# A change to a kernel

A Trainium2 kernel in raw Bass. Each change is traced through the code before it is run; then its result is given, and at the end why.

## The inputs

From the reference program:

~~~python
kernel_name = 'mk_gnn_preln_d2_gnn_r8_2c0e8a'
~~~

The reference program's inputs, by name, type and shape:

~~~text
x: float32 [3750, 256]
src: int32 [63750]
dst: int32 [63750]
edge_type_8: int32 [63750]
L0_gnn_conv_weights: float32 [8, 4, 256, 64]
L0_gnn_attn_l: float32 [8, 4, 64]
L0_gnn_attn_r: float32 [8, 4, 64]
L0_gnn_h_bias: float32 [256]
L1_gnn_W_in: float32 [256, 256]
L1_gnn_b_in: float32 [256]
L1_gnn_W_agg: float32 [3, 256, 256]
L1_gnn_W_self: float32 [3, 256, 256]
L1_gnn_b_hid: float32 [3, 256]
L1_gnn_W_out: float32 [256, 256]
L1_gnn_b_out: float32 [256]
~~~

## The kernel

This version passes the check below. Parts that the changes do not touch are left out, as marked.

~~~python
import concourse.bass as bass
from concourse import mybir
from collections import namedtuple
from contextlib import ExitStack, nullcontext
FP32 = mybir.dt.float32
BF16 = mybir.dt.bfloat16
F16 = mybir.dt.float16
I16 = mybir.dt.int16
I32 = mybir.dt.int32
ALU = mybir.AluOpType
ACT = mybir.ActivationFunctionType
AX = mybir.AxisListType
P = 128
N, E, F, R, H, D = 3750, 63750, 256, 8, 4, 64
# ... lines 15 to 17 left out
NC = 8
# ... lines 19 to 22 left out
U, G = 12, 3
QT = 4
NQT = U // QT
UH = U * H
TB = U * G
ADDED = U
TURNS = -(-E // (P * TB))
TURNS_SORTED = -(-(E + ADDED * N) // (P * TB))
SUBS = TURNS * G
CT, CR = 7, 4
T = CT * P
# ... lines 34 to 40 left out
WK, CQ = 16, 512
NQ = P // WK
NREAL = -(-N // WK)
NTW = NBLK * P // WK
W1, W2 = NREAL - 2 * SUBS, 2
# ... lines 46 to 54 left out
CHUNK_END = (6, 11, 17, 23, 28, 34, 40, SUBS - 1)
RM = H * (2 * U + U + 1)
MW = 3 * P
KB = 5
WLEN = 9600
Build = namedtuple("Build", "free pair evicted")
class Chain:
    def __init__(self, eng, sem, before=0):
        self.eng, self.sem, self.before, self.n = eng, sem, before, 0
    def link(self, ins):
        ins.then_inc(self.sem, 1)
        self.n += 1
        self.eng.wait_ge(self.sem, self.before + self.n)
def gnn_kernel(nc, x, src, dst, etype, conv_w, attn_l, attn_r, h_bias, w_in, b_in, w_agg, w_self,
               b_hid, w_out, b_out, out):
    ctx = ExitStack()
    with ctx:
# ... lines 72 to 74 left out
        def sb(name, shape, dt=FP32):
            return gat.enter_context(nc.sbuf_tensor(name, shape, dt))
# ... lines 77 to 85 left out
        passed = nc.alloc_semaphore("passed")
        s_ga = [nc.alloc_semaphore(f"rows_gathered{g}") for g in range(G * NQT)]
# ... lines 88 to 102 left out
        dst_tab = dram("dst_tab", [CT, P, P], I16)
        mask_tab = dram("mask_tab", [CT, P, MW])
# ... lines 105 to 110 left out
        flags_i = kept("flags_i", [1, 4], I32)
# ... lines 112 to 115 left out
        fidx_i = sb("fidx_i", [P, T + U], I32)
# ... lines 117 to 120 left out
        base_i = sb("base_i", [1, NS], I32)
        idx_ring = sb("idx_ring", [P, TB], I32)
        io_i = sb("io_i", [P, P + 1], I32)
# ... lines 124 to 129 left out
        wlr = sb("wlr", [P, K2, 2 * RH])
        eps_c = sb("eps_c", [P, 1])
        stats = sb("stats", [P, 2, 4, 6])
        mv = sb("mv", [P, 2, 4, 2])
        std = sb("std", [P, 2, 4])
# ... lines 135 to 141 stand in the diff
        lo_i = sb("lo_i", [1, NWIN], I32)
        past_i = sb("past_i", [1, NTW + 1], I32)
        code = side[:, 0:512].bitcast(F16).rearrange("p (s n) -> p s n", s=RING)
        other = side[:, 512:2560].bitcast(F16).rearrange("p (s n) -> p s n", s=RING)
        counts = side[:, 2560:3072].bitcast(F16).rearrange("p (s n) -> p s n", s=2)
        held = {}
        def turns_of(eng):
            return eng.value_load(turns_i[0:1, 0:1], min_val=TURNS, max_val=TURNS_SORTED)
        starts_held = []
        def tile_starts(dve, first, many):
# ... lines 152 to 155 left out
            return [dve.snap(r, min_val=0, max_val=T - DEPTH) for r in regs]
        built = Build(*[nc.alloc_semaphore(a) for a in ("pair_free", "pair_ready", "window_evicted")])
        s_rel = nc.alloc_semaphore("codes_shifted")
        s_stored = [nc.alloc_semaphore(f"window_stored{i}") for i in range(2)]
# ... lines 160 to 164 left out
        def window_dve(dve, w, par, k, lo):
            dve.wait_ge(s_rel, w + 1)
            dve.wait_ge(built.free, w * DEPTH + DEPTH)
            for j in range(DEPTH):
                s = par * DEPTH + j
# ... lines 170 to 179 left out
        def window_act(act, w, par, seq, bank):
            act.wait_ge(built.free, w * DEPTH + (DEPTH + RING))
            act.wait_ge(s_stored[par], seq * 16 + 16)
            act.activation(counts[:, par, :], PS[:, bank, :], ACT.Copy).then_inc(built.evicted, 1)
        def window_sp(sp, w, par):
            sp.wait_ge(built.evicted, w + 3)
            if not isinstance(w, int):
                sp.sem_inc(passed, 1)
            sp.dma_start(a_tab[bass.ds(w * P, P), :], counts[:, par, :]).then_inc(s_stored[par], 16)
        def when(eng, flag):
            if flag is None:
                return nullcontext()
            return eng.If(eng.value_load(flags_i[0:1, flag:flag + 1], min_val=0, max_val=1) > 0)
# ... lines 193 to 200 left out
        def wait_past(eng, s, count):
            if not isinstance(count, int) or count > 0:
                eng.wait_ge(s, count)
# ... lines 204 to 218 left out
        with nc.Block() as block:
# ... lines 220 to 240 left out
            def _(pool):
# ... lines 242 to 245 left out
                for a, v in zip((key, dstm, srcr, typr), (N - 1, -1, PADSRC, 0)):
                    pool.memset(a[:, CR:CT, :], float(v)).then_inc(s_tail, 1)
                pool.memset(fidx_i[:, CR * P:T + U], 0).then_inc(s_tail, 1)
                pool.memset(col_t[:, CR * P:T], -1.0).then_inc(s_tail, 1)
                pool.memset(code_t[:, CR * P:T], 0.0).then_inc(s_tail, 1)
                pool.memset(typ_t[:, CR * P:T], 0.0).then_inc(s_tail, 1)
                pool.memset(dstloc[:, CR * P:T], -1.0).then_inc(s_tail, 1)
                at = 0
                for c, end in enumerate(CHUNK_END):
                    pool.memset(thr[0:1, at:end + 1], float(c * CW)).then_inc(s_tail, 1)
                    at = end + 1
                pool.wait_ge(s_tail, 9 + NC)
            @block.vector
            def _(dve):
                for v, buf in zip((N - 1, -1, PADSRC, 0), raw):
                    dve.memset(buf[:, 3:CR, :], v).then_inc(s_pad, 1)
# ... lines 262 to 272 left out
                for buf, to in zip(raw, (key, dstm, srcr, typr)):
                    dve.tensor_copy(to[:, 0:CR, :], buf[:, 0:CR, :]).then_inc(s_cv, 1)
# ... lines 275 to 277 left out
        def tile_ends(flag=None):
            s_fc, s_tp, s_br = sem("ends_picked"), sem("ends_turned"), sem("ends_rowed")
            with nc.Block() as block:
                @block.vector
                def _(dve):
                    with when(dve, flag):
# ... lines 284 to 290 left out
                        dve.sem_inc(passed, 1)
# ... lines 292 to 340 left out
        def sort_edges(flag, key_array, other_array):
# ... lines 342 to 356 left out
            with nc.Block() as block:
# ... lines 358 to 374 left out
                def _(pool):
                    with when(pool, flag):
                        pool.iota(entry_i, pattern=[[1, SW]], base=0, channel_multiplier=SW).then_inc(s_e, 1)
                        with pool.Fori(0, SW // 4) as i:
                            for s in range(4):
                                pool.wait_ge(s_cp, i * 8 + 2 * s + 2)
                                pool.sem_inc(s_is, 1)
# ... lines 382 to 386 left out
                        pool.sem_inc(s_sd, 1)
# ... lines 388 to 396 left out
                def _(dve):
                    with when(dve, flag):
# ... lines 399 to 427 left out
                        dve.sem_inc(passed, 1)
                        with dve.Fori(0, N) as v:
# ... lines 430 to 439 left out
                            dve.sem_inc(passed, 1)
# ... lines 441 to 467 left out
        def tile_tables(c0, c1, flag=None):
            nc_ = c1 - c0
            cut_at = (c1 - c0) * P
            s_f, s_tt, s_te, s_mk, s_ms, s_bb = (sem("rows_made"), sem("rows_turned"), sem("tiles_made"),
# ... lines 472 to 475 left out
            with nc.Block() as block:
                @block.vector
                def _(dve):
                    with when(dve, flag):
# ... lines 480 to 498 left out
                        for i, to in enumerate((typ_t, dstloc, fidx_i, code_t, col_t)):
# ... lines 500 to 504 left out
                            at = c0 * P
                            while at < c1 * P:
# ... lines 507 to 521 left out
                                at = end
                @block.tensor
                def _(pe):
                    with when(pe, flag):
# ... lines 526 to 534 left out
                def _(pool):
                    with when(pool, flag):
                        m = mk_all[:, 0:nc_, :, :]
                        k = scaled[:, 0:nc_, :]
                        c = Chain(pool, s_mk)
# ... lines 540 to 547 left out
                def _(sp):
                    with when(sp, flag):
                        sp.wait_ge(s_mk, 6)
                        sp.dma_start(mask_tab[c0:c1, :, :].rearrange("c p n -> p c n"),
                                     mk_all[:, 0:nc_, :, :].rearrange("p c m j -> p c (m j)")).then_inc(s_ms, 16)
                        sp.dma_start(dst_tab[c0:c1, :, :].rearrange("c p j -> p c j"), dst16[:, 0:nc_, :]
                                     ).then_inc(s_ms, 16)
# ... lines 555 to 561 stand in the diff
                        for i in range(2)]
        hi, lo, many, upto, none, over = [stg[0:1, 5200 + 256 * i:5200 + 256 * i + NTW] for i in range(6)]
        csx = stg[0:1, 6800:6800 + NS * (U + 1)].rearrange("p (s t) -> p s t", s=NS)
        cbx = stg[0:1, 7800:7800 + NS * U].rearrange("p (s t) -> p s t", s=NS)
        cnx = work[0:1, 8192:8192 + NS * U].rearrange("p (s t) -> p s t", s=NS)
        subs_of = lambda a: a[0:1, 0:NS * U].rearrange("p (s t) -> p s t", s=NS)
        DUP = 14
        with nc.Block() as block:
            @block.vector
            def _(dve):
                dve.memset(x_all[:, NBLK - 1:32, :], 0.0).then_inc(s_xz, 1)
                c = Chain(dve, s_w)
                starts = win_f[:, 0:NTW].unsqueeze(1).to_broadcast([P, CT, NTW])
                first, last = small[:, 51:51 + CT], small[:, 4:4 + CT]
                c.link(dve.tensor_scalar(last, key[:, :, P - 1], float(NQ), None, ALU.mult))
                c.link(dve.tensor_tensor(ended, last.unsqueeze(2).to_broadcast([P, CT, NTW]), starts, ALU.is_lt))
                c.link(dve.tensor_scalar(first, key[:, :, 0], float(NQ), -float(P), ALU.mult, ALU.add))
                c.link(dve.tensor_tensor(begun, first.unsqueeze(2).to_broadcast([P, CT, NTW]), starts, ALU.is_lt))
                c.link(dve.memset(none, 0.0))
                same_t = stg[0:1, 8704:8704 + 512]
                c.link(dve.memset(small[0:1, 29:31], 0.0))
                at = 0
                while at < T - DUP:
                    size = min(512, T - DUP - at)
                    c.link(dve.tensor_tensor(same_t[:, 0:size], base_r[0:1, at + DUP:at + DUP + size],
                                             base_r[0:1, at:at + size], ALU.is_equal))
                    for k, upper in enumerate((TILES, TILES_SORTED)):
                        size_k = min(size, upper - DUP - at)
                        if size_k > 0:
                            c.link(dve.tensor_reduce(small[0:1, 34:35], same_t[:, 0:size_k], AX.X, ALU.add))
                            c.link(dve.tensor_tensor(small[0:1, 29 + k:30 + k], small[0:1, 29 + k:30 + k],
                                                     small[0:1, 34:35], ALU.add))
                    at += size
                c.link(dve.scalar_tensor_tensor(small[0:1, 29:30], small[0:1, 30:31], small[0:1, 26:27],
                                                small[0:1, 29:30], ALU.mult, ALU.add))
                dve.wait_ge(s_wc, 1)
                c.link(dve.tensor_scalar(hi, PS[0:1, 6, 0:NTW], small[0:1, 27:28], 1.0, ALU.min, ALU.max))
                c.link(dve.scalar_tensor_tensor(lo, hi, -1.0, PS[0:1, 5, 0:NTW], ALU.add, ALU.min))
                c.link(dve.tensor_tensor(many, hi, lo, ALU.subtract))
                c.link(dve.tensor_tensor_scan(upto, many, none, 0.0, ALU.add, ALU.add))
                c.link(dve.tensor_scalar(over, many, float(DEPTH), None, ALU.is_gt))
                c.link(dve.tensor_reduce(small[0:1, 30:31], over, AX.X, ALU.add))
                c.link(dve.tensor_tensor(small[0:1, 29:30], small[0:1, 29:30], small[0:1, 30:31], ALU.add))
                c.link(dve.tensor_scalar(flags_i[0:1, 1:2], small[0:1, 29:30], 0.0, None, ALU.is_gt))
# ... lines 606 to 608 left out
                c.link(dve.tensor_copy(past_i[:, 1:NTW + 1], upto))
                spots = TURNS_SORTED
                row = stg[0:1, 8704:8704 + spots]
                below = stg[0:1, 8768:8768 + (NC - 1) * spots].rearrange("p (c j) -> p c j", c=NC - 1)
                c.link(dve.tensor_copy(row, base_i[0:1, 0:spots * G:G]))
                c.link(dve.tensor_scalar(small[0:1, 36:36 + NC - 1], iota_w[0:1, 1:NC], float(CW), None, ALU.mult))
                c.link(dve.tensor_tensor(
                    below, row.unsqueeze(1).to_broadcast([1, NC - 1, spots]),
                    small[0:1, 36:36 + NC - 1].unsqueeze(2).to_broadcast([1, NC - 1, spots]), ALU.is_lt))
                c.link(dve.tensor_reduce(small[0:1, 44:44 + NC - 1], below, AX.X, ALU.add))
# ... lines 619 to 627 stand in the diff
                for c in range(CT):
                    pe.matmul(PS[0:1, 5, 0:NTW], ones[:, 0:1], ended[:, c, :], start=(c == 0), stop=(c == CT - 1))
                pe.wait_ge(s_w, 4)
                for c in range(CT):
                    mm = pe.matmul(PS[0:1, 6, 0:NTW], ones[:, 0:1], begun[:, c, :], start=(c == 0),
                                   stop=(c == CT - 1))
# ... lines 634 to 652 left out
            def _(sp):
# ... lines 654 to 665 left out
                at = 0
                for a, n in ((csx, U + 1), (cbx, U), (cnx, U)):
                    for h in range(H):
                        sp.dma_start(rm_tab[:, at:at + n].unsqueeze(0), a).then_inc(s_rw, 16)
                        at += n
                sp.wait_ge(s_rw, 16 * 3 * H)
# ... lines 672 to 674 left out
        def ln_stats(dve, rows, c, slot, stats_done, var_ready):
# ... lines 676 to 678 left out
            dve.sem_inc(passed, 1)
# ... lines 680 to 692 left out
        with nc.Block() as block:
            @block.vector
            def _(dve):
# ... lines 696 to 702 left out
                def step(c, slot, first, last):
                    if not last:
                        ln_stats(dve, x_rows(c + 1), c + 1, 1 - slot, s_bs, s_vr)
                    if not first:
                        wait_past(dve, s_tp, c - 1)
                    ln_finish(dve, x_rows(c), c, slot, s_sd, s_rs, s_hn, hN[:, slot, :, :])
                    if not isinstance(c, int) or c > 1:
                        keep(c - 2, slot)
# ... lines 711 to 732 left out
            def _(act):
# ... lines 734 to 736 left out
                def step(c, slot, first, last):
                    if not last:
                        roots(c + 1, 1 - slot)
                    act.wait_ge(s_tp, c + 1)
                    if not first:
                        wait_past(act, s_el, c - 1)
                    act.sem_inc(passed, 1)
                    banks = PS[:, 2 * slot:2 * slot + 2, :]
                    act.activation(hTs[:, slot, :, :], banks, ACT.Relu).then_inc(s_ht, 1)
                    act.activation(hT[:, :, bass.ds(c * CW, CW)], banks, ACT.Relu).then_inc(s_ht, 1)
# ... lines 747 to 749 left out
            def _(pe):
# ... lines 751 to 759 left out
                def step(c, slot, first, last):
                    pe.wait_ge(s_hn, c * 4 + 4)
                    if not first:
                        wait_past(pe, s_ht, 2 * (c - 1))
                    for b in range(4):
                        for k in range(K2):
                            mm = pe.transpose(PS[:, 2 * slot + k, b * P:(b + 1) * P],
                                              hN[:, slot, b, k * P:(k + 1) * P], ident[:, :])
                    mm.then_inc(s_tp, 1)
                    if not first:
                        halves(c - 1, 1 - slot)
# ... lines 771 to 773 left out
            def _(sp):
# ... lines 775 to 781 left out
                sp.wait_ge(s_et, 16 * NC)
# ... lines 783 to 823 left out
        by_head = lambda a: a.rearrange("p (h t) -> p h t", h=H)
# ... lines 825 to 828 left out
        (s_ix, s_gat, s_sa, s_sd, s_oh, s_db, s_ew, s_oT, s_er, s_sel, s_mk, s_c1, s_v, s_c2, s_r, s_c3, s_cd, s_c4,
# ... lines 830 to 839 left out
        def settle(eng, i):
            if not isinstance(i, int):
                eng.sem_inc(passed, 1)
        def num(i, j, per, plus):
            return i * (G * per) + (j * per + plus)
        def after(i, j, d):
            return i + (j + d) // G, (j + d) % G
        def window_no(i, j, k):
            return num(i, j, W2, W1 + k)
        def window_pair(i, j, k):
            return (W1 + k) % 2, num(i, j, 1, (W1 + k) // 2)
        def inside(i, j):
# ... lines 852 to 859 stand in the diff
            return upto
# ... lines 861 to 883 stand in the diff
                for slot in range(2):
                    pool.wait_ge(s_fs[slot], 16 * 2 * NBLK)
                pool.wait_ge(s_pr, 16)
                def gather(s, sem_, idx):
# ... lines 888 to 913 stand in the diff
                for slot in range(2):
                    act.sem_inc(s_stored[slot], 16)
                w = 0
                for b in range(NBLK):
                    for cc in range(4):
# ... lines 919 to 924 left out
                        act.copy(fout[:, slot, :, F:FE],
                                 elr[:, b, 0, 2 * cc * H:(2 * cc + 2) * H].rearrange("p (r h) -> p r h", r=2)
# ... lines 927 to 933 left out
                def weigh(i, j):
# ... lines 935 to 937 left out
                    act.activation(fac[:, 0:H], fac_x[:, 0:H], ACT.Exp).then_inc(s_fx, 1)
                def scale(i, j, q, half):
                    for u in range(half * QT // 2, (half + 1) * QT // 2):
                        s = j * U + q * QT + u
                        for h in range(H):
# ... lines 943 to 946 left out
                def index(i, j, q):
                    act.wait_ge(s_gat, num(i, j, NQT, q + 1 + NQT))
                    act.sem_inc(passed, 1)
                    t = (j * NQT + q) * QT
                    act.copy(idx_ring[:, t:t + QT], fidx_i[:, bass.ds(num(i, j, U, G * U + q * QT), QT)]).then_inc(s_ix, 1)
# ... lines 952 to 955 left out
                def step(i, j, last=False):
                    nxt = after(i, j, 1)
                    for half in range(2):
                        scale(i, j, 2, half)
                    if not isinstance(i, int):
                        for q in range(NQT):
                            index(i, j, q)
                    if not last:
                        act.wait_ge(s_rs, num(i, j, 2, 2))
                        weigh(*nxt)
                    keep(i, j)
                    for k in range(W2):
                        if not last:
                            if k == 0:
                                act.wait_ge(s_ex, num(*nxt, 1, 2))
                            scale(*nxt, 1, k)
                        window_act(act, window_no(i, j, k), *window_pair(i, j, k), BBS[0])
# ... lines 973 to 989 left out
                def part(c):
                    first = c == 0
                    if not first:
                        turned(c - 1)
                    if c < NC:
# ... lines 995 to 1004 stand in the diff
                        scale(0, 0, 1, half)
                walk(act, step, part, begin)
            @block.tensor
            def _(pe):
# ... lines 1009 to 1022 left out
                def er_of(i, j):
                    pe.wait_ge(s_oT, num(i, j, 1, 1))
                    pe.wait_ge(s_ew, num(i, j, 16, 16))
                    pe.wait_ge(s_sel, num(i, j, 1, 1))
                    settle(pe, i)
# ... lines 1028 to 1060 left out
                def quarter_sum(i, j, q):
                    pe.wait_ge(s_oh, num(i, j, NQT, q + 1))
                    if q:
                        pe.wait_ge(s_sa, num(i, j, NQT - 1, q))
# ... lines 1065 to 1073 left out
                    mm.then_inc(s_gat, 1)
                def step(i, j, last=False):
                    nxt, then = after(i, j, 1), after(i, j, 2)
                    if not last:
                        turn_scores(*nxt)
                    quarter_sum(i, j, 0)
                    if not last:
                        turn_ends(*nxt)
                    quarter_sum(i, j, 1)
                    if not last:
                        turn_carries(*nxt)
                    old_row(i, j)
                    quarter_sum(i, j, 2)
                    pe.wait_ge(s_rs, num(i, j, 2, 2))
                    settle(pe, i)
                    pe.matmul(PS[0:1, OUTS[j], 0:EXT], ones[0:1, 0:1], carried[:, 0:EXT], start=False, stop=True,
                              skip_group_check=True).then_inc(s_grp, 1)
                    if not last:
                        turn_back(*nxt)
                    if inside(*then):
                        er_of(*then)
                    for k in range(W2):
                        w = window_no(i, j, k)
                        window_pe(pe, w, window_pair(i, j, k)[0], BBS[0], w + 2)
                def part(c):
                    if c == 0:
                        return
                    d = c - 1
                    pe.wait_ge(s_hn, 4 * d + 4)
                    pe.wait_ge(s_tb, d + 1)
                    for b in range(4):
                        for k in range(K2):
                            mm = pe.transpose(BOUND[:, k, b * P:(b + 1) * P], hn[:, b, k * P:(k + 1) * P], ident[:, :])
                    mm.then_inc(s_t2, 1)
                    pe.wait_ge(s_ht, d + 1)
                    pe.wait_ge(s_w, 16 * 4)
                    for f in range(K2):
                        for k in range(K2):
                            mm = pe.matmul(BOUND[:, f, :], win[:, k, f * P:(f + 1) * P], k2(mid)[:, k, :],
                                           start=(k == 0), stop=(k == K2 - 1))
                    mm.then_inc(s_wi, 1)
                    pe.wait_ge(s_h0, 4 * d + 4)
                    for b in range(4):
                        for k in range(K2):
                            mm = pe.matmul(BOUND[:, b // 2, (b % 2) * F:(b % 2 + 1) * F],
# ... lines 1119 to 1125 stand in the diff
                    turn_ends(0, 0)
                    turn_carries(0, 0).then_inc(s_cd, 1)
                    turn_back(0, 0)
                pe.wait_ge(s_fe, 2 * 4 * NBLK)
                walk(pe, step, part, begin)
            @block.vector
            def _(dve):
# ... lines 1133 to 1139 left out
                dve.sem_inc(built.free, RING)
                dve.sem_inc(built.pair, 1)
                dve.sem_inc(built.evicted, 2)
                dve.sem_inc(s_gat, NQT)
                for s in (s_er, s_sel, s_ex, s_grp):
                    dve.sem_inc(s, 1)
                dve.sem_inc(s_ev, G)
                dve.sem_inc(s_in, 1)
# ... lines 1148 to 1156 left out
                def make_turned(i, j):
                    dve.wait_ge(s_db, num(i, j, 16, 16))
# ... lines 1159 to 1174 left out
                def score(i, j):
                    for q in range(NQT):
                        dve.wait_ge(s_ga[j * NQT + q], i * (16 * QT) + 16 * QT)
# ... lines 1178 to 1183 left out
                def scan(i, j):
                    dve.wait_ge(s_v, num(i, j, 1, 1))
                    dve.wait_ge(s_mk, num(i, j, 80, 80))
# ... lines 1187 to 1207 left out
                def bring(i, j):
                    dve.wait_ge(s_fx, num(i, j, 1, 1))
                    dve.wait_ge(s_grp, num(i, j, 1, 1))
                    dve.tensor_tensor(carried[:, 0:F].rearrange("p (h d) -> p h d", h=H),
                                      ROW_PS[:, 0:F].rearrange("p (h d) -> p h d", h=H),
                                      fac[:, 0:H].unsqueeze(2).to_broadcast([1, H, D]), ALU.mult).then_inc(s_rs, 1)
                    dve.tensor_tensor(carried[:, F:EXT], ROW_PS[:, F:EXT], fac[:, 0:H], ALU.mult).then_inc(s_rs, 1)
# ... lines 1215 to 1223 left out
                def onehots(i, j, q):
                    dve.wait_ge(s_gat, num(i, j, NQT, q + 1))
# ... lines 1226 to 1235 left out
                def step(i, j, last=False):
                    nxt, then = after(i, j, 1), after(i, j, 2)
                    if not isinstance(i, int):
                        dve.tensor_copy(dcol[:, j:j + 1], dsel[:, bass.ds(num(i, j, 1, 0), 1)]).then_inc(s_dc, 1)
                    if not last:
                        score(*nxt)
                    onehots(i, j, NQT - 1)
                    if not last:
                        scan(*nxt)
                    if inside(*then):
                        make_turned(*then)
                    w = window_no(i, j, 0)
                    los = tile_starts(dve, w, W2)
                    shift_codes(dve, w, los)
                    if not last:
                        carry(*nxt)
                        onehots(*nxt, 0)
                        shift(*nxt, now=(i, j))
                        onehots(*nxt, 1)
                    else:
                        dve.wait_ge(s_cd, num(*nxt, 1, 1))
                        bring(i, j)
                    window_dve(dve, w, window_pair(i, j, 0)[0], 0, los[0])
                    if not last:
                        scale(*nxt)
                    window_dve(dve, window_no(i, j, 1), window_pair(i, j, 1)[0], 1, los[1])
                    if inside(*then):
                        select(*then)
                def part(c):
                    if c == NC:
                        return
                    xc = xb[c % 2]
                    dve.wait_ge(s_xl[c % 2], 32 * (c // 2) + 32)
                    dve.wait_ge(s_hl, 16 * c + 16)
                    k = Chain(dve, s_x1, X1_STEPS * c)
                    k.link(dve.tensor_scalar(rden[:, :, :], hin[:, :, F:EXT], 0.5, None, ALU.max))
                    k.link(dve.reciprocal(rden[:, :, :], rden[:, :, :]))
                    heads = hin[:, :, 0:F].rearrange("p b (h d) -> p b h d", h=H)
                    k.link(dve.tensor_tensor(heads, heads, rden[:, :, 0:H].unsqueeze(3).to_broadcast([P, 4, H, D]), ALU.mult))
                    k.link(dve.tensor_tensor(b4(xc), b4(xc), hb_b[:, :].unsqueeze(1).to_broadcast([P, 4, F]), ALU.add))
                    k.link(dve.tensor_tensor(b4(xc), b4(xc), hin[:, :, 0:F], ALU.add))
                    rows = lambda b: b4(xc)[:, b, :]
                    ln_stats(dve, rows, c, 0, s_bs, s_vr)
                    wait_past(dve, s_t2, c)
                    ln_finish(dve, rows, c, 0, s_sd2, s_rs2, s_hn, hn)
# ... lines 1281 to 1287 stand in the diff
                    score(0, 0)
                    scan(0, 0)
                    carry(0, 0, first=True)
                    shift(0, 0)
                    onehots(0, 0, 0)
                    onehots(0, 0, 1)
                    scale(0, 0)
                walk(dve, step, part, begin)
            @block.sync
            def _(sp):
# ... lines 1298 to 1300 left out
                sp.dma_start(a_tab[NREAL * P:NTW * P, :].rearrange("(w p) c -> p w c", p=P),
                             outs[:, 0:1, 0:CQ // 2].bitcast(F16).to_broadcast([P, NTW - NREAL, CQ])).then_inc(s_hz, 16)
                sp.dma_start(feat_tab[PADSRC * R:PADSRC * R + 1, :], pad_row[:, :]).then_inc(s_pr, 16)
                def load_x(c):
                    xc = b4(xb[c % 2])
                    if c == NC - 1:
# ... lines 1307 to 1313 left out
                for w in range(W1):
                    window_sp(sp, w, w % 2)
                sp.wait_ge(s_hz, 32)
                sp.sem_inc(s_hs, 16 * G)
                sp.sem_inc(s_tb, 1)
                sp.sem_inc(s_st, 16)
# ... lines 1320 to 1323 left out
                def load_dst(i, j):
                    wait_past(sp, s_oT, num(i, j, 1, 0))
                    settle(sp, i)
                    sp.dma_start(dst_b, dst_tab.rearrange("(o c) p j -> o (c p j)", o=1)[
                        :, bass.ds(num(i, j, U * P, 0), U * P)].to_broadcast([P, U * P])).then_inc(s_db, 16)
                def load_er(i, j):
                    sp.wait_ge(s_er, num(i, j, 1, 1))
                    settle(sp, i)
                    sp.dma_start(er_win[:, :], er_tab[bass.ds(base_of(i, j), P), :]).then_inc(s_ew, 16)
                def load_masks(i, j):
                    wait_past(sp, s_c4, num(i, j, 1, 0))
                    settle(sp, i)
                    rows = mask_tab.rearrange("c p n -> (c p) n")
                    for h in range(H):
                        sp.dma_start(mk[h * U:(h + 1) * U, :], rows[bass.ds(num(i, j, U, 0), U), :]).then_inc(s_mk, 16)
                    sp.dma_start(rm[:, :], rm_tab[bass.ds(num(i, j, 1, 0), 1), :]).then_inc(s_mk, 16)
                def store_group(i, j):
                    sp.wait_ge(s_ev, num(i, j, 1, 4))
                    settle(sp, i)
                    sp.wait_ge(s_hs, num(i, j, 16, 16 * G))
                    settle(sp, i)
                    sp.dma_start(h_tab[bass.ds(base_of(i, j), P), :], outs[:, j, :]).then_inc(s_hs, 16)
                def store_windows(i, j):
                    for k in range(W2):
                        window_sp(sp, window_no(i, j, k), window_pair(i, j, k)[0])
                def load_h(c, stores):
                    sp.wait_ge(s_hs, stores)
                    settle(sp, stores)
                    wait_past(sp, s_x1, X1_STEPS * c)
                    sp.dma_start(hin[:, :, :], h_rows[c, :, :, :]).then_inc(s_hl, 16)
                def store_part(c):
                    if c < NC:
                        sp.wait_ge(s_xb, c + 1)
                        sp.dma_start(x1_rows[c, :, :, :], b4(xb[c % 2])).then_inc(s_sx, 16)
                    if c > 0:
                        sp.wait_ge(s_tb, c + 1)
                        sp.dma_start(y_rows[c - 1, :, :, :], b4(mid)).then_inc(s_st, 16)
                def reload(c):
                    if c + 2 < NC:
                        sp.wait_ge(s_sx, 16 * c + 16)
                        load_x(c + 2)
                def finished():
                    sp.wait_ge(s_sx, 16 * NC)
                    sp.wait_ge(s_st, 16 * NC + 16)
                load_masks(0, 0)
# ... lines 1369 to 1371 left out
                for to, w in ((wag, w_agg), (wse, w_self)):
                    sp.dma_start(to.rearrange("p l k n -> p (l k) n"),
                                 w.rearrange("l (k p) n -> p (l k) n", p=P)).then_inc(s_w, 16)
                for j in range(2):
# ... lines 1376 to 1429 stand in the diff
        REAL = NTW
        past_held = {}
        def pairs_of(eng, w):
            if eng.engine not in past_held:
                past_held[eng.engine] = [eng.alloc_register(f"pairs{j}") for j in range(2)]
            eng.load(past_held[eng.engine], past_i[0:1, bass.ds(w, 2)])
            return [eng.snap(eng.snap(r) & 2047, min_val=0, max_val=T + NTW) for r in past_held[eng.engine]]
        def ring_slot(buf, p):
            return buf[:, bass.ds(p & (RING - 1), 1), :].rearrange("p o n -> p (o n)")
        with nc.Block() as block:
            @block.vector
            def _(dve):
                with when(dve, 1):
                    dve.sem_inc(s_rt, 1)
                    dve.sem_inc(again.free, RING)
                    dve.sem_inc(again.evicted, 1)
                    with dve.Fori(0, REAL) as w:
                        first, upto = pairs_of(dve, w)
                        lo = dve.value_load(lo_i[0:1, bass.ds(w, 1)], min_val=0, max_val=T - 1)
                        with dve.Fori(first, upto) as p:
                            t = (p - first + lo).with_bounds(min_val=0, max_val=T - 1)
# ... lines 1451 to 1460 left out
            def _(pe):
                with when(pe, 1):
                    with pe.Fori(0, REAL) as w:
                        first, upto = pairs_of(pe, w)
# ... lines 1465 to 1474 left out
                        pe.sem_inc(passed, 1)
            @block.scalar
            def _(act):
                with when(act, 1):
                    with act.Fori(0, REAL) as w:
                        upto = pairs_of(act, w)[1]
                        act.wait_ge(again.free, upto + RING)
# ... lines 1482 to 1484 left out
            def _(sp):
                with when(sp, 1):
                    sp.sem_inc(s_as, 16)
                    sp.sem_inc(s_rs, 16)
# ... lines 1489 to 1526 left out
        with nc.Block() as block:
            @block.sync
            def _(sp):
# ... lines 1530 to 1547 left out
                sp.sem_inc(s_rf, 1)
                sp.sem_inc(s_rg, 1)
                for ug in range(NU):
# ... lines 1551 to 1562 left out
                    with sp.If(flag > 0):
                        with sp.Fori(0, NBLK) as kb:
                            sp.wait_ge(s_rf, kb + (NBLK * ug + 1))
                            if ug < NQ:
                                sp.sem_inc(passed, 1)
# ... lines 1568 to 1570 left out
            def _(act):
                for j in range(PARTS):
                    act.wait_ge(s_yl[j % 2], 16 * (j // 2) + 16)
                    part = y_sb[0][:, j * KB:(j + 1) * KB, :, :]
                    act.activation(part[:, :, 0, :], rows_in[:, j % 2, :, :], ACT.Copy).then_inc(s_yh, 1)
                    act.wait_ge(s_yr, j + 1)
                    act.activation(part[:, :, 1, :], rows_in[:, j % 2, :, :], ACT.Copy).then_inc(s_ym, 1)
                for ug in range(NU):
# ... lines 1579 to 1590 left out
                    else:
                        act.wait_ge(s_tf, ug + 1)
                        last = rows_in[:, u % 2, :, :]
# ... lines 1594 to 1596 left out
                        else:
                            act.dma_start(out[u * CQ:u * CQ + P, :], last[:, 0, :]).then_inc(s_ot[u % 2], 16)
                            act.dma_start(out[u * CQ + P:N, :], last[0:N - u * CQ - P, 1, :]).then_inc(s_ot[u % 2], 16)
# ... lines 1600 to 1676 left out
            def _(dve):
                flag = dve.value_load(flags_i[0:1, 1:2], min_val=0, max_val=1)
                def count_part(ug, part):
# ... lines 1680 to 1687 left out
                    if part:
                        add = dve.tensor_tensor(dsum[:, 0:n], dsum[:, 0:n], dpart[:, 0:n], ALU.add)
                        add.then_inc(s_rv, 1)
                        dve.wait_ge(s_rv, ug * (PARTS + 1) + part)
                    if part == PARTS - 1:
                        with dve.If(flag > 0):
                            with dve.Fori(0, NBLK) as kb:
                                dve.wait_ge(s_rl, kb * 16 + (NBLK * ug * 16 + 16))
                                dve.sem_inc(passed, 1)
                                dve.tensor_tensor(dsum[:, 0:n], dsum[:, 0:n], r_sb[:, 0:n], ALU.add).then_inc(s_rg, 1)
                                dve.wait_ge(s_rg, kb + (NBLK * ug + 2))
                                dve.sem_inc(passed, 1)
                        dve.sem_inc(s_da, 1)
                for j in range(PARTS):
                    part = y_sb[0][:, j * KB:(j + 1) * KB, :, :]
                    raw = rows_in[:, j % 2, :, :]
                    dve.wait_ge(s_yh, j + 1)
                    dve.tensor_tensor(raw, raw, part[:, :, 0, :], ALU.subtract).then_inc(s_yr, 1)
                    dve.wait_ge(s_ym, j + 1)
                    dve.tensor_tensor(part[:, :, 2, :], raw, part[:, :, 1, :], ALU.subtract).then_inc(s_y0, 1)
# ... lines 1708 to 1758 left out
~~~

## The check

Each version is built for the chip and then run in the instruction-level simulator with its race detector on. The run must end, and the outputs must be finite and agree with the reference within bounds. A version can fail by a data race, a semaphore race, a deadlock, NaN or inf, wrong values, a read of memory that it has not written, or a refusal by the build. The simulator fills memory that was never written with NaN and refuses most reads of bytes that still belong to an earlier tile.

## Change 1, to the kernel above

~~~diff
--- before.py
+++ after.py
@@ -135,7 +135,7 @@
         rstd = sb("rstd", [P, 2, 4])
         small = sb("small", [P, 64])
         turns_i = sb("turns_i", [1, 1], I32)
-        cuts_i = sb("cuts_i", [1, NC + 1], I32)
+        late_i, early_i = sb("late_i", [1, NC + 1], I32), sb("early_i", [1, NC], I32)
         thr = sb("thr", [1, SUBS])
         win_f = sb("win_f", [P, NWIN])
         rel = sb("rel", [P, 8, DEPTH])
@@ -555,7 +555,7 @@
                         sp.wait_ge(s_ms, 32)
                         sp.sem_inc(passed, 1)
         tile_tables(0, CR)
-        tile_tables(CR, CT, 2)
+        tile_tables(CR, CT)
         s_w, s_wc, s_ws, s_ri, s_rw, s_xz = (sem("window_steps"), sem("windows_counted"), sem("window_sums"),
                                              sem("row_masks"), sem("row_masks_stored"), sem("x_zeroed"))
         ended, begun = [stg[:, 1792 + i * CT * NTW:1792 + (i + 1) * CT * NTW].rearrange("p (c w) -> p c w", c=CT)
@@ -619,9 +619,15 @@
                 c.link(dve.tensor_scalar(small[0:1, 26:27], small[0:1, 26:27], float(TURNS), None, ALU.add))
                 c.link(dve.tensor_scalar(small[0:1, 44:44 + NC - 1], small[0:1, 44:44 + NC - 1], small[0:1, 26:27],
                                          None, ALU.min))
-                c.link(dve.memset(cuts_i[0:1, 0:1], 0))
-                c.link(dve.tensor_copy(cuts_i[0:1, 1:NC], small[0:1, 44:44 + NC - 1]))
-                c.link(dve.tensor_copy(cuts_i[0:1, NC:NC + 1], turns_i[0:1, 0:1]))
+                c.link(dve.tensor_scalar(small[0:1, 36:36 + NC - 1], small[0:1, 44:44 + NC - 1], 1.0,
+                                         small[0:1, 26:27], ALU.add, ALU.min))
+                c.link(dve.memset(late_i[0:1, 0:1], 0))
+                c.link(dve.tensor_copy(late_i[0:1, 1:NC], small[0:1, 36:36 + NC - 1]))
+                c.link(dve.tensor_copy(late_i[0:1, NC:NC + 1], turns_i[0:1, 0:1]))
+                c.link(dve.tensor_tensor(small[0:1, 45:44 + NC - 1], small[0:1, 45:44 + NC - 1],
+                                         small[0:1, 36:36 + NC - 2], ALU.max))
+                c.link(dve.tensor_copy(early_i[0:1, 0:NC - 1], small[0:1, 44:44 + NC - 1]))
+                c.link(dve.tensor_copy(early_i[0:1, NC - 1:NC], turns_i[0:1, 0:1]))
             @block.tensor
             def _(pe):
                 pe.wait_ge(s_w, 2)
@@ -852,8 +858,8 @@
             return not isinstance(i, int) or i * G + j < SUBS
         X1_STEPS = 5
         s_xl = [sem(f"x_loaded{i}") for i in range(2)]
-        def chunk(eng, c, turn):
-            past, upto = [eng.value_load(cuts_i[0:1, c + j:c + j + 1], min_val=0, max_val=TURNS_SORTED) for j in range(2)]
+        def chunk(eng, past_at, upto_at, turn):
+            past, upto = [eng.value_load(a, min_val=0, max_val=TURNS_SORTED) for a in (past_at, upto_at)]
             with eng.If(upto - past > 0):
                 with eng.Fori(past, upto) as i:
                     turn(i)
@@ -861,23 +867,14 @@
         def at(s):
             return s // G, s % G
         def walk(eng, step, part, begin):
-            with when(eng, 3):
-                begin(False)
-                for s in range(SUBS):
-                    step(s // G, s % G, last=(s == SUBS - 1))
-                    if s - 1 in CHUNK_END:
-                        part(CHUNK_END.index(s - 1))
-                part(NC - 1)
-                part(NC)
-            with when(eng, 2):
-                def turn(i):
-                    for j in range(G):
-                        step(i, j)
-                begin(True)
-                for c in range(NC):
-                    chunk(eng, c, turn)
-                    part(c)
-                part(NC)
+            def turn(i):
+                for j in range(G):
+                    step(i, j)
+            begin()
+            for c in range(NC):
+                chunk(eng, late_i[0:1, c:c + 1], late_i[0:1, c + 1:c + 2], turn)
+                part(c)
+            part(NC)
         with nc.Block() as block:
             @block.gpsimd
             def _(pool):
@@ -888,26 +885,17 @@
                     pool.indirect_dma_start(
                         out=ring[:, s, 0:FE], out_offset=None, in_=feat_tab[:, :],
                         in_offset=bass.IndirectOffsetOnAxis(ap=idx, axis=0)).then_inc(sem_, 16)
-                with when(pool, 3):
-                    for s in range(SUBS):
-                        i, j = at(s)
-                        for q in range(NQT):
-                            if s >= G:
-                                pool.wait_ge(s_gat, num(i, j, NQT, q + 1 - (G - 1) * NQT))
-                            for u in range(q * QT, (q + 1) * QT):
-                                gather(j * U + u, s_ga[j * NQT + q], fidx_i[:, s * U + u:s * U + u + 1])
-                with when(pool, 2):
-                    n = turns_of(pool)
-                    def gathers(i, j):
-                        for q in range(NQT):
-                            pool.wait_ge(s_ix, num(i, j, NQT, q + 1))
-                            settle(pool, i)
-                            for u in range(j * U + q * QT, j * U + (q + 1) * QT):
-                                gather(u, s_ga[j * NQT + q], idx_ring[:, u:u + 1])
-                    with pool.Fori(0, n) as i:
-                        for j in range(G):
-                            gathers(i, j)
-                    gathers(n, 0)
+                n = turns_of(pool)
+                def gathers(i, j):
+                    for q in range(NQT):
+                        pool.wait_ge(s_ix, num(i, j, NQT, q + 1))
+                        settle(pool, i)
+                        for u in range(j * U + q * QT, j * U + (q + 1) * QT):
+                            gather(u, s_ga[j * NQT + q], idx_ring[:, u:u + 1])
+                with pool.Fori(0, n) as i:
+                    for j in range(G):
+                        gathers(i, j)
+                gathers(n, 0)
             @block.scalar
             def _(act):
                 act.wait_ge(s_in, 7)
@@ -995,10 +983,9 @@
                         root(c)
                     if not first:
                         rest(c - 1)
-                def begin(dynamic):
-                    if dynamic:
-                        for q in range(G * NQT):
-                            act.copy(idx_ring[:, q * QT:(q + 1) * QT], fidx_i[:, q * QT:(q + 1) * QT]).then_inc(s_ix, 1)
+                def begin():
+                    for q in range(G * NQT):
+                        act.copy(idx_ring[:, q * QT:(q + 1) * QT], fidx_i[:, q * QT:(q + 1) * QT]).then_inc(s_ix, 1)
                     weigh(0, 0)
                     act.wait_ge(s_ex, 2)
                     for half in range(2):
@@ -1119,7 +1106,7 @@
                                            k2(h0)[:, k, b * P:(b + 1) * P], wag[:, 0, k, :],
                                            start=(k == 0), stop=(k == K2 - 1))
                     mm.then_inc(s_t3, 1)
-                def begin(dynamic):
+                def begin():
                     er_of(0, 0)
                     er_of(0, 1)
                     turn_scores(0, 0)
@@ -1281,7 +1268,7 @@
                     dve.wait_ge(s_hn, 4 * c + 4)
                     dve.tensor_tensor(b4(xc), b4(xc), bout_b[:, :].unsqueeze(1).to_broadcast([P, 4, F]), ALU.add
                                       ).then_inc(s_xb, 1)
-                def begin(dynamic):
+                def begin():
                     for v in range(2):
                         make_turned(0, v)
                         select(0, v)
@@ -1376,54 +1363,28 @@
                     load_dst(0, j)
                     load_er(0, j)
                 load_masks(0, 1)
-                with when(sp, 3):
-                    for s in range(SUBS):
-                        i, j = at(s)
-                        if s - 1 in CHUNK_END:
-                            load_h(CHUNK_END.index(s - 1), 16 * (s + G))
-                        if s + 2 < SUBS:
-                            load_dst(*at(s + 2))
-                        if s + 2 < SUBS:
-                            load_masks(*at(s + 2))
+                n = turns_of(sp)
+                def turn(i):
+                    for j in range(G):
+                        load_dst(*after(i, j, 2))
+                        load_er(*after(i, j, 2))
+                        load_masks(*after(i, j, 2))
                         store_group(i, j)
-                        if s + 2 < SUBS:
-                            load_er(*at(s + 2))
-                        if s - 3 in CHUNK_END:
-                            store_part(CHUNK_END.index(s - 3))
-                        if s - 4 in CHUNK_END:
-                            reload(CHUNK_END.index(s - 4))
                         store_windows(i, j)
-                    load_h(NC - 1, 16 * (SUBS + G))
-                    for c in range(NC + 1):
-                        if c == NC or CHUNK_END[c] + 3 >= SUBS:
-                            store_part(c)
-                        elif CHUNK_END[c] + 4 >= SUBS:
-                            reload(c)
-                    finished()
-                    for par in range(2):
-                        sp.wait_ge(s_stored[par], 16 + 16 * ((NREAL + 1 - par) // 2))
-                with when(sp, 2):
-                    n = turns_of(sp)
-                    def turn(i):
-                        for j in range(G):
-                            load_dst(*after(i, j, 2))
-                            load_er(*after(i, j, 2))
-                            load_masks(*after(i, j, 2))
-                            store_group(i, j)
-                            store_windows(i, j)
-                    for c in range(NC):
-                        upto = chunk(sp, c, turn)
-                        load_h(c, upto * (16 * G) + 16 * G)
-                        store_part(c)
-                        reload(c)
-                    store_part(NC)
-                    finished()
-                    for par in range(2):
-                        sp.wait_ge(s_stored[par], n * (16 * G) + (16 + 16 * ((W1 + 1 - par) // 2)))
-                        sp.sem_inc(passed, 1)
-                    for s, per in ((s_mk, 16 * (H + 1)), (s_db, 16), (s_ew, 16)):
-                        sp.wait_ge(s, n * (G * per) + 2 * per)
-                        sp.sem_inc(passed, 1)
+                for c in range(NC):
+                    upto = chunk(sp, late_i[0:1, c:c + 1], early_i[0:1, c:c + 1], turn)
+                    load_h(c, upto * (16 * G) + 16 * G)
+                    chunk(sp, early_i[0:1, c:c + 1], late_i[0:1, c + 1:c + 2], turn)
+                    store_part(c)
+                    reload(c)
+                store_part(NC)
+                finished()
+                for par in range(2):
+                    sp.wait_ge(s_stored[par], n * (16 * G) + (16 + 16 * ((W1 + 1 - par) // 2)))
+                    sp.sem_inc(passed, 1)
+                for s, per in ((s_mk, 16 * (H + 1)), (s_db, 16), (s_ew, 16)):
+                    sp.wait_ge(s, n * (G * per) + 2 * per)
+                    sp.sem_inc(passed, 1)
         end_phase()
         again = Build(*[sem(a) for a in ("pair_free", "pair_ready", "window_evicted")])
         s_rt, s_as, s_rs = sem("rest_taken"), sem("counts_stored"), sem("rest_stored")
~~~

### Trace

1. The hunks in order.
 - `cuts_i` [1,9] is replaced by `late_i` [1,9] and `early_i` [1,8], both int32 on one partition.
 - `tile_tables(CR, CT, 2)` loses its flag and always runs on tile columns 4 to 6. It touches `mask_tab`, `dst_tab`, `fidx_i`, `code_t`, `col_t`, `typ_t` and `dstloc`.
 - The cut arithmetic writes `small[36:43]`, `small[45:51]`, `late_i` and `early_i`.
 - `chunk` takes two addresses. `walk` keeps only the register-driven loop.
 - Pool, ACT, PE, DVE and SP lose the flag 3 arm, and the flag 2 arm becomes unconditional. `begin` loses its argument.
 - SP splits each chunk in two, with `load_h` between the halves and `store_part`/`reload` after the second.

2. Constants. TB = 36 and P*TB = 4608. TURNS = ceil(63750/4608) = 14, and TURNS_SORTED = ceil(108750/4608) = 24. SUBS = 42. NREAL = ceil(3750/16) = 235, so W1 = 235 - 84 = 151. T = 896.

3. Are the new cut values legal and ordered? `small[44:51]` holds cut[0..6], capped by `small[26]`. The new `tensor_scalar` adds 1.0, takes the min with pointer scalar `small[26]`, and writes `small[36:43]`. Those bytes held the thresholds for `below`, whose last reader is an earlier `c.link`, and each link waits for completion. All operands start at partition 0, so no quadrant mismatch exists. `late_i[1:8]` receives seven values, `late_i[0]` is 0 and `late_i[8]` is the turn count, so all nine words are written.

4. `early`: the `tensor_tensor` writes `small[45:51]`, six words, from itself and `small[36:42]`, six words. So early[c] = max(cut[c], late[c]) for c = 1 to 6, early[0] = cut[0], and early[7] = n. The in-place operand is an exact overlap. A VectorE `tensor_tensor` has no two-port mode by the Trainium skill's page "VectorE: DVE Perf Modes", so the split-half overlap hazard does not arise. All eight words of `early_i` are written.

5. Do both walks cover each turn once? Take n = 14 with example cuts 2, 4, 6, 8, 10, 12, 13. Then late = 0, 3, 5, 7, 9, 11, 13, 14, 14 and early = 2, 4, 6, 8, 10, 12, 13, 14. SP runs [0,2), [2,3), [3,4), [4,5), and so on to [13,14), then an empty range. Other engines run [0,3), [3,5), and so on. With equal cuts 5, 5, late is 6, 6 and early[1] = max(5,6) = 6, so no turn repeats. The ranges never reverse, and `eng.If(upto - past > 0)` skips empty ones.

6. Could `load_h` read a chunk before its rows are final? cut[c] counts turns whose first base is below threshold c+1 times CW. `load_h(c, upto * 48 + 48)` uses upto = early[c], which is at least cut[c]. The bias 48 comes from `sp.sem_inc(s_hs, 16 * G)`. Every store of those turns has therefore landed.

7. Does the extra turn's `store_group` race with the chunk load in flight? That turn has index at least cut[c], so its start base is at or above the chunk's end, provided bases do not fall, which the counting itself relies on. The store writes P rows upward from `base_of(i, j)`, away from the rows being read. The lines that build `base_i` are left out. On the printed lines the ranges are disjoint.

8. Can SP and the others block each other? For c = 1 in the example, SP does turn 3, then `load_h` waits for `s_hs` 4*48+48 and `s_x1` 5. The five steps come from DVE `part(0)`, reached after turn 2, which SP has already served. DVE `part(0)` needs `s_hl` 16, already issued. SP then serves turn 4, which engines run before their `part(1)`. Only afterwards does `store_part(1)` wait on `s_xb` 2. Nothing in turn 4 needs `part(1)`. The last chunk has early[7] = late[8], an empty second half, so it behaves like the old order.

9. Is `hin` overwritten while in use? `load_h(c)` waits for 5*c steps of `s_x1`. The fifth link of `part(c-1)` is the last read of `hin`. The next write follows that completion, and DVE's next read waits for `s_hl` 16*c+16. Closed.

10. Do the loops read tables past tile 511 when n = 14? The last SP step (13,2) loads masks for sub 43, rows 516 to 527, and `load_dst` reaches the same tiles. Those lie in `mask_tab[4]` and `dst_tab[4]`, formerly written only under flag 2. The now unconditional `tile_tables(CR, CT)` writes both, and SP waits for `s_ms` 32 before leaving. Its sources `key`, `dstm`, `srcr` and `typr` in columns CR:CT are filled by Pool's memsets, with `s_tail` waited. With n = 24 the highest tile is 74*12 = 888, below 896.

11. Index ring. ACT `begin` writes all 36 columns in nine copies, each incrementing `s_ix`. Pool (0,0,0) waits for 1, and the ninth quarter waits for 9. In turn i, `index` copies tiles for turn i+1 after `s_gat`; turn 13 reads up to tile 539, inside `fidx_i`. `gathers(n, 0)` waits 9n+1 to 9n+3, which turn 13 supplies. DVE's `score(n, 0)` consumes them. Pad tiles point to PADSRC, whose row SP writes and Pool awaits through `s_pr`.

12. Windows. Dynamic numbers run from 151 to 151 + 84 - 1 = 234 for n = 14, exactly NREAL windows. The final `s_stored` wait is n*48 + 16 + 16*76 for parity 0 (windows 0, 2, ... 150), and 16*75 for parity 1; each turn stores three per parity. The counts agree. For n = 24 the numbers exceed NTW; the size of `a_tab` is left out, and that path's window numbering is unaltered.

13. Drains. `s_mk` gains 80 per `load_masks`: two before the loop and 3n inside, equal to n*240 + 160. `s_db` and `s_ew` are likewise n*48 + 32. No load is left in flight.

14. Names and build. `begin()` is called without arguments, and the printed bodies use no `dynamic`. `cuts_i` has no printed reader left. SP now does 32 `value_load`s for chunks instead of 16, so register supply is a question; the printed lines and the Trainium skill do not say how many are kept live. SBUF growth is one small row, so no sum is needed.

15. Weighing. Cuts, coverage, counts and drains all balance. The riskiest new access is `load_h` beside the extra turn's store into `h_tab`, closed by the early bound with the `s_hs` wait and by bases at or above the chunk end. The tile 512 to 527 mask reads are closed by the unconditional table build. Remaining doubt lies in SP registers and unseen helper lines. The forecast is a pass.

Verdict before the run: it passes the check (chance of passing: 79 in 100).

### Result

The version passed the check. It also gave the right result on a Trainium2 chip.

## Why change 1 passed

A near version read memory that it had not written, or went out of bounds:

~~~text
RuntimeError: Attempt to read data for DRAM tensor dst_tab accessed memory that's partially uninitialized
~~~

From that version to this one (the hunks that bear on the fault; 5 others are left out):

~~~diff
--- before.py
+++ after.py
@@ -556,5 +556,5 @@
                         sp.sem_inc(passed, 1)
         tile_tables(0, CR)
-        tile_tables(CR, CT, 2)
+        tile_tables(CR, CT)
         s_w, s_wc, s_ws, s_ri, s_rw, s_xz = (sem("window_steps"), sem("windows_counted"), sem("window_sums"),
                                              sem("row_masks"), sem("row_masks_stored"), sem("x_zeroed"))
~~~

The SP block, which does not go through `walk`, now runs its own `turn` loop on every input, and each step loads two subs ahead: `load_dst(*after(i, j, 2))`. With `TURNS` = 14, turn 13 asks for sub 42 at j = 1 and sub 43 at j = 2. At `U` = 12 tiles per sub these are tiles 504 to 515 and 516 to 527. `tile_tables(0, CR)` fills only `dst_tab[0:4]`, tiles 0 to 511. The rest comes from the second call. Here `tile_tables(CR, CT)` carries no flag, so `dst_tab[4]` and `mask_tab[4]` are always stored, and `sp.wait_ge(s_ms, 32)` holds SP until they land.

No change to the loop is among the hunks that bear on the fault, so the near version also looped unconditionally, but it kept `tile_tables(CR, CT, 2)`. Its message names `dst_tab` as "partially uninitialized", which fits sub 42: 8 tiles written, 4 not. That this is the load refused is likely, as the message gives no index. The original kernel kept that loop under `when(sp, 2)`, the same flag as the table build; its other arm guarded `load_dst` with `s + 2 < SUBS`.

The deciding rule comes from the code and the message: a DRAM read must cover only stored bytes. The moved `load_h` is kept right by `early_i` and `upto * (16 * G) + 16 * G`, granted that bases rise; this near run does not test that.

The trace in hindsight. Step 10 decided it: it found the look-ahead past tile 511 and closed it with the unflagged table build. It named only sub 43, while sub 42 (tiles 504 to 515) already crosses the boundary.

One figure there is false: "the highest tile is 74*12 = 888". At n = 24 the last sub loaded is 73, tiles 876 to 887, so 888 is the exclusive end; the bound of 896 still holds.

Step 7 rested on the left-out `base_i` lines, and step 12's `NTW` comparison on the left-out `NBLK`. The pass settles the register doubt of step 14 for this build and the unseen helpers for this input. The 24-turn path is not shown to have run.

To carry over. When a flagged loop with look-ahead loads is made unconditional, compute the last trip's furthest load and check that the stores filling those table rows no longer sit under the old flag.
